# A change to a kernel

A Trainium2 kernel in raw Bass. Each change is traced through the code before it is run; then its result is given, and at the end why.

## The inputs

From the reference program:

~~~python
kernel_name = 'mk_adaln_d1_jaxref_r4_26d60f'
~~~

The reference program's inputs, by name, type and shape:

~~~text
L0_attn_X: float32 [2, 1024, 512]
L0_attn_W_in: float32 [512, 1536]
L0_attn_b_in: float32 [1536]
L0_attn_W_out: float32 [512, 512]
L0_attn_b_out: float32 [512]
L0_attn_gamma: float32 [512]
L0_attn_beta: float32 [512]
L0_ffn_gate_w: float32 [512, 8]
L0_ffn_w_gate: float32 [8, 512, 352]
L0_ffn_w_up: float32 [8, 512, 352]
L0_ffn_w_down: float32 [8, 352, 512]
L0_ffn_sw_gate: float32 [512, 704]
L0_ffn_sw_up: float32 [512, 704]
L0_ffn_sw_down: float32 [704, 512]
L0_c: float32 [2, 512]
L0_wmod: float32 [512, 3072]
~~~

## The kernel

This version passes the check below. Parts that the changes do not touch are left out, as marked.

~~~python
import numpy as np
import concourse.bass as bass
from concourse import mybir
from contextlib import ExitStack
F32, F32R, I32 = mybir.dt.float32, mybir.dt.float32r, mybir.dt.int32
ALU, ACT, AX = mybir.AluOpType, mybir.ActivationFunctionType, mybir.AxisListType
P = 128
B, S, D = 2, 1024, 512
T = B * S
NT = T // P
NB = NT // B
GT = 4
# ... lines 13 to 48 left out
def build(nc, X, W_in, b_in, W_out, b_out, gamma, beta, gate_w, w_gate, w_up, w_down,
# ... lines 50 to 56 left out
    with ctx:
# ... lines 58 to 77 left out
        with ExitStack() as a_phase:
# ... lines 79 to 95 left out
            hz = al("hz", [P, GT, D])
# ... lines 97 to 103 left out
        bc_s = sb("bc_s", [P, B, D])
# ... lines 105 to 109 left out
        bc_sb, bc_cb, bc_g = bc_s, bc_gb, bc_c
# ... lines 111 to 124 left out
        st6 = sb("st6", [P, 6])
        mv1 = sb("mv1", [P, NT, 2])
        mv2 = sb("mv2", [P, NT, 2])
        ve = sb("ve", [P, 3, NT])
        rs = sb("rs", [P, 3, NT])
# ... lines 130 to 178 left out
        with ExitStack() as a_phase:
            al = region(a_phase)
            xring = al("xring", [P, GT, D])
# ... lines 182 to 221 left out
        gbuf = [bc_s[:, 0, :], bc_c[:, 0, :], bc_ga[:, 1, :]]
# ... lines 223 to 228 left out
        both_g, both_u = bc_s[:, 1, :], bc_c[:, 1, :]
# ... lines 230 to 237 left out
        bank = [ctx.enter_context(nc.psum_tensor(f"bank{i}", [P, GN], F32)) for i in range(8)]
        T_BANKS, K_BANKS, V_BANKS, W_BANK, MISC_BANK = (0, 1), (2, 4), (3, 5), 6, 7
# ... lines 240 to 243 left out
        COL_BANK = V_BANKS[1]
# ... lines 245 to 261 left out
        dve_step, pool_step = sem("dve_step"), sem("pool_step")
        sc_ready, first_mm, first_row, spread_mm = sem("sc_ready"), sem("first_mm"), sem("first_row"), sem("spread_mm")
        s0_ready = sem("s0_ready")
# ... lines 265 to 268 left out
        ve1_ready, rs1_ready, x_read = sem("ve1_ready"), sem("rs1_ready"), sem("x_read")
# ... lines 270 to 332 left out
        def _(sp):
# ... lines 334 to 344 left out
            def load_x(n):
                if n >= GT:
                    sp.wait_ge(x_read, n - GT + 1)
                sp.dma_start(xring[:, n % GT, :], tile_rows(X, n % NT)).then_inc(x_in[n % GT], 16)
# ... lines 349 to 476 left out
        def _(pool):
            steps = [0]
            def link(ins):
                steps[0] += 1
                ins.then_inc(pool_step, 1)
                pool.wait_ge(pool_step, steps[0])
# ... lines 483 to 489 left out
            def first_power(t):
                pool.wait_ge(ve1_ready, t + 1)
                pool.tensor_tensor(rs[:, 0, t:t + 1], ve[:, 0, t:t + 1], nhalf[:, 0:1], ALU.pow).then_inc(rs1_ready, 1)
            def second_power(t):
                pool.wait_ge(ve2_ready, t + 1)
                link(pool.tensor_tensor(rs[:, 1, t:t + 1], ve[:, 1, t:t + 1], nhalf[:, 0:1], ALU.pow))
                pool.tensor_tensor(nm2[:, t:t + 1], mv2[:, t, 0:1], rs[:, 1, t:t + 1], ALU.mult).then_inc(rs2_ready, 1)
# ... lines 497 to 500 left out
            def third_power(t):
                pool.wait_ge(ve3_ready, t + 1)
                pool.tensor_tensor(rs[:, 2, t:t + 1], ve[:, 2, t:t + 1], nhalf[:, 0:1], ALU.pow).then_inc(rs3_ready, 1)
# ... lines 504 to 589 left out
        def _(act):
# ... lines 591 to 605 left out
            def normed(t):
# ... lines 607 to 609 left out
                nc.scalar.activation(hz[:, 2 + t % 2, :], hz[:, t % 2, :], ACT.Identity, bias=nm2[:, t:t + 1],
                                     scale=rs[:, 1, t:t + 1]).then_inc(z_ready, 1)
# ... lines 612 to 616 left out
            def k_row(t):
# ... lines 618 to 620 left out
                nc.scalar.activation(ksb[:, t % 2, :], bank[K_BANKS[t % 2]][:, :], ACT.Copy).then_inc(k_copied, 1)
            def k_square(t):
                if t:
                    act.wait_ge(v_sq, t)
                nc.scalar.activation(junk[:, :], bank[K_BANKS[t % 2]][:, :], ACT.Square,
                                     accum_out=nrm[:, t, 0:1]).then_inc(k_sq, 1)
            def v_square(t):
# ... lines 628 to 630 left out
                nc.scalar.activation(junk[:, :], bank[V_BANKS[t % 2]][:, :], ACT.Square,
                                     accum_out=nrm[:, t, 1:2]).then_inc(v_sq, 1)
            def read_misc(name):
# ... lines 634 to 636 left out
                if name == "s1":
                    last = nc.scalar.activation(bc_s[:, 1, :], src, ACT.Copy)
# ... lines 639 to 661 left out
            act.wait_ge(spread_mm, 1)
# ... lines 663 to 668 left out
            act.wait_ge(spread_mm, 4)
            nc.scalar.activation(bc_s[:, 0, :], bank[K_BANKS[0]][:, :], ACT.Copy).then_inc(s0_ready, 1)
# ... lines 671 to 720 left out
            def x_normed(t):
                n = NT + t
                act.wait_ge(x_in[n % GT], 16 * (n // GT + 1))
                nc.scalar.activation(xring[:, n % GT, :], xring[:, n % GT, :], ACT.Identity, bias=nm1[:, t:t + 1],
                                     scale=rs[:, 0, t:t + 1]).then_inc(xh_ready, 1)
# ... lines 726 to 872 left out
                m, half = M_OF[c % NR], half_of(par, last)
                at = c // NR * half
                r = RM[m]
                act.wait_ge(r_mul, 2 * NR * u + c + 1 + 1)
                if c == 0:
                    act.wait_ge(down_mm, CT * u + 1)
                nc.scalar.activation(gtR[0:r, m, at:at + half], gbuf[c % 3][0:r, 0:half], ACT.Copy)\
                    .then_inc(r_hi, 1)
            shared(0)
            s_silu_of(1, 0)
            s_silu_of(1, 1)
            act.wait_ge(lg_ready, 1)
            nc.scalar.activation(sc[:, :, :], sc[:, :, :], ACT.Exp).then_inc(exp_ready, 1)
            s_hi_of(1, 0)
            shared(1)
            shared(2)
            expert_hi(0, 0, 0)
            expert_hi(0, 0, 1)
            shared(3)
            expert_hi(0, 0, 2)
            nc.scalar.preload_act_table(ACT.Silu)
            picked_hi(0, 0, range(CT))
            act.wait_ge(loops_ready, 1)
            more = nc.scalar.value_load(loops[0:1, 0:1], min_val=E // 2 - 1, max_val=ENTRIES // 2 - 1)
            final = nc.scalar.value_load(loops[0:1, 1:2], min_val=E - 2, max_val=ENTRIES - 2)
            def pair(first, last):
                for par in range(2):
                    u = first + par
                    ahead = not (last and par)
                    for c in range(2 * NR):
                        if ahead and c and ROWS_AT[c - 1]:
                            picked_hi(u + 1, 1 - par, ROWS_AT[c - 1])
                        if M_OF[c % NR] == NR - 1:
                            r_both_of(u, par, last, c)
                            if c:
                                r_hi_of(u, par, last, c - 1)
                        r_silu_of(u, par, last, c)
                        if c and M_OF[c % NR] < NR - 1:
                            r_hi_of(u, par, last, c - 1)
                        if ahead and c in EW_AT:
                            expert_hi(u + 1, 1 - par, EW_AT[c])
                        for place in GB_AT[c]:
                            select_gb(u, par, last, place)
                    r_hi_of(u, par, last, 2 * NR - 1)
                    for place in GB_AT[-1]:
                        select_gb(u, par, last, place)
                    if ahead and CTS[1 - par] > DC:
                        picked_hi(u + 1, 1 - par, (DC,))
                    end_copy(u, par, last)
            with act.Fori(0, more) as i:
                pair(2 * i, False)
            pair(final, True)
        @block.vector
        def _(dve):
            steps = [0]
            def link(ins):
                steps[0] += 1
                ins.then_inc(dve_step, 1)
                dve.wait_ge(dve_step, steps[0])
            def shared_in_lo(k):
                dve.wait_ge(sg_hi, k + 1)
                dve.tensor_tensor(sgu[:, 1, k, :], sgraw[:, k, :], sgu[:, 0, k, :].bitcast(F32), ALU.subtract)\
                    .then_inc(sg_lo, 1)
            def shared_down_lo(half):
                dve.wait_ge(sd_hi, half + 1)
                at = slice(half * NS // 2, (half + 1) * NS // 2)
                dve.tensor_tensor(sd[:, 1, at, :], sdraw[:, at, :], sd[:, 0, at, :].bitcast(F32), ALU.subtract)\
                    .then_inc(sd_lo, 1)
                if half:
                    dve.wait_ge(sd_lo, 2)
                    dve.memset(sd[SM[-1]:P, 1, NS - 1, :].bitcast(F32), 0.0).then_inc(sd_lo, 1)
            def statistics(row, mv, ve_col, ready):
                link(dve.bn_stats(st6[:, :], row))
                link(dve.bn_aggr(mv, st6[:, :]))
                dve.tensor_scalar_add(ve_col, mv[:, 1:2], EPS).then_inc(ready, 1)
            def x_statistics(t):
                dve.wait_ge(x_in[t % GT], 16 * (t // GT + 1))
                statistics(xring[:, t % GT, :], mv1[:, t, :], ve[:, 0, t:t + 1], ve1_ready)
            def modulated(t):
                b, row = t // NB, hz[:, t % 2, :]
# ... lines 953 to 959 stand in the diff
                dve.scalar_tensor_tensor(row, xring[:, t % GT, :], mv1[:, t, 0:1], bc_c[:, b, :], ALU.subtract, ALU.mult)\
# ... lines 961 to 967 stand in the diff
            def tokens_lo(t):
                dve.wait_ge(t_hi, t + 1)
                dve.tensor_tensor(tokens(t, 1), chunked(bank[T_BANKS[t % 2]][:, :]), tokens(t, 0).bitcast(F32),
                                  ALU.subtract).then_inc(t_lo, 1)
            def weights_lo(i, chunks=range(DC)):
                for k in chunks:
                    dve.wait_ge(w_hi, DC * i + k + 1)
                    dve.scalar_tensor_tensor(wkv[:, 1, i, k, :], rawkv[i][:, k, :], gb_col[:, 0, k:k + 1],
                                             wkv[:, 0, i, k, :].bitcast(F32), ALU.mult, ALU.subtract).then_inc(w_lo, 1)
            def bias_rows(i):
                dve.wait_ge(bias_hi, i + 1)
                dve.scalar_tensor_tensor((bk, bv)[i][:, :], (bk, bv)[i][:, :].bitcast(F32), nodd[:, :],
                                         bank[(W_BANK, MISC_BANK)[i]][:, :], ALU.mult, ALU.add).then_inc(bias_ready, 1)
            def products(t):
                def pairs(a):
                    return a.rearrange("p (f two) -> p f two", two=2)
                v = bank[V_BANKS[t % 2]]
                dve.wait_ge(k_copied, t + 1)
                dve.wait_ge(v_mm, t + 1)
                if t >= 2:
                    dve.wait_ge(w_mm, t - 1)
                dve.tensor_tensor(prod[:, t % 2, ROT:], v[:, :], ksb[:, t % 2, :], ALU.mult)
                dve.tensor_tensor(pairs(prod[:, t % 2, 0:ROT]), pairs(v[:, 0:ROT])[:, :, ::-1],
                                  pairs(ksb[:, t % 2, 0:ROT]), ALU.mult).then_inc(multiplied, 1)
                dve.wait_ge(multiplied, t + 1)
                if t < GT:
                    dve.wait_ge(misc_read, MISC.index("cos_a") + 1)
                elif t < NB:
                    dve.wait_ge(misc_read, MISC.index("cos_b") + 1)
                def rotary(a):
                    return a.rearrange("p (i f two) -> p i f two", i=2, two=2)
                table = cs[:, t % NB, :, :].unsqueeze(3).to_broadcast([P, 2, P, 2])
                dve.tensor_tensor(rotary(tq[:, t % 2, :]), rotary(prod[:, t % 2, 0:D]), table, ALU.mult)\
                    .then_inc(turned_kv, 1)
            def read_misc(name):
                src = bank[MISC_BANK]
                dve.wait_ge(misc_mm, MISC.index(name) + 1)
                if name == "c1":
                    dve.tensor_scalar_add(bc_c[:, 1, :], src[:, :], 1.0).then_inc(misc_read, 1)
                elif name == "qbias":
                    dve.wait_ge(bias_in, 16)
                    dve.tensor_tensor(q_col[:, 0, :], src[:, 0:DC], b_col[:, :], ALU.add).then_inc(misc_read, 1)
                elif name[0] == "a":
                    b = int(name[1])
                    dve.tensor_scalar_add(a_col[:, b, :], src[:, 0:DC], 0.5).then_inc(misc_read, 1)
                    dve.wait_ge(misc_read, MISC.index(name) + 1)
                    link(dve.tensor_tensor(q_col[:, 1, :], a_col[:, b, :], q_col[:, 0, :], ALU.mult))
                    link(dve.tensor_copy(qah[:, b, 0, :], q_col[:, 1, :]))
                    dve.tensor_tensor(qah[:, b, 1, :], q_col[:, 1, :], qah[:, b, 0, :].bitcast(F32), ALU.subtract)\
                        .then_inc(a_ready, 1)
                    if b:
                        dve.wait_ge(a_ready, B)
                        for i in range(2):
                            src = qah[:, :, i, :].rearrange("p b k -> p k b").unsqueeze(3).to_broadcast([P, DC, B, Q4])
                            last = dve.tensor_copy(qas[:, :, i, :, :], src)
                        last.then_inc(a_ready, 1)
                else:
                    value, gate = mrow[:, 0, :], mrow[:, 1, :]
                    dve.tensor_copy(value, src[:, :]).then_inc(misc_read, 1)
                    dve.wait_ge(misc_read, MISC.index(name) + 1)
                    link(dve.scalar_tensor_tensor(gate, value, -1.0, value, ALU.mult, ALU.max))
                    link(dve.tensor_scalar_max(gate, gate, 0.25))
                    link(dve.tensor_scalar(junk_rows, value, 0.0, 2.0, ALU.is_ge, ALU.mult))
                    link(dve.scalar_tensor_tensor(gate, junk_rows, -1.0, gate, ALU.add, ALU.mult))
                    dve.tensor_scalar_add(value[2 * Q4:3 * Q4, :], value[2 * Q4:3 * Q4, :], 1.0).then_inc(mod_rows, 1)
            def wo_lo_part(k):
                dve.wait_ge(wo_hi, k + 1)
                dve.tensor_tensor(wo[:, 1, k, :], rawo[:, k, :], wo[:, 0, k, :].bitcast(F32), ALU.subtract)\
                    .then_inc(wo_lo, 1)
            def scaled_q_lo(b, k):
                dve.wait_ge(swq_hi, DC * b + k + 1)
                dve.scalar_tensor_tensor(swq[:, 1, k, :], wqT[:, k, :], a_col[:, b, k:k + 1],
                                         swq[:, 0, k, :].bitcast(F32), ALU.mult, ALU.subtract).then_inc(swq_lo, 1)
            junk_rows = bc_ga[:, 0, :]
            dve.wait_ge(consts, 1)
            link(dve.tensor_reduce(rowsel[:, :], ident[:, :].rearrange("p (k r) -> p r k", k=4), AX.X, ALU.add))
            for b in range(B):
                dve.tensor_tensor(pair1[:, b:b + 1], ident[:, Q4 * b:Q4 * b + 1], ident[:, Q4 * b + 1:Q4 * b + 2], ALU.add)
            dve.tensor_tensor(pairs4[:, :], rowsel[:, 0:1], rowsel[:, 1:2], ALU.add)
            link(dve.tensor_scalar_mul(nodd[:, :], rowsel[:, 1:2], -1.0))
            dve.tensor_copy(cntf[:, 0:1], nodd[:, :]).then_inc(marks, 1)
            x_statistics(0)
            dve.wait_ge(first_mm, 2)
            dve.tensor_copy(mrow[:, 1, :], bank[W_BANK][:, :]).then_inc(first_row, 1)
            dve.wait_ge(spread_mm, 2)
            at = B * DC
            dve.tensor_copy(gb_col[:, :, :].rearrange("p i k -> p (i k)"), bank[COL_BANK][:, at:at + 2 * DC])
# ... lines 1055 to 1068 stand in the diff
            dve.wait_ge(table_in, 32)
            dve.tensor_tensor(cos, cos, sin, ALU.mult).then_inc(sincos, 1)
            for t in range(NT):
                if t:
                    products(t - 1)
                    for name in SLOT_B.get(t - 1, ()):
                        if name in BY_VECTOR:
                            read_misc(name)
                if t + 2 < NT:
                    modulated(t + 2)
                if 1 <= t < NT - 1:
                    tokens_lo(t + 1)
                if t + 3 < NT:
                    x_statistics(t + 3)
                if t in (8, 9):
                    wo_lo_part(2 * (t - 8))
                    wo_lo_part(2 * (t - 8) + 1)
                if NB + 2 <= t < NB + 2 + DC:
                    scaled_q_lo(0, t - NB - 2)
            products(NT - 1)
            def m_block(b, i):
                dve.wait_ge(mk_mm, i + 1 if i < DC - 1 else M_BLOCKS)
                dve.scalar_tensor_tensor(m32[:, i, :], bank[M_BANKS[b][i]][:, :], gb_col[:, 0, i:i + 1], bc_ga[:, b, :],
                                         ALU.mult, ALU.mult).then_inc(m32_ready, 1)
            def m_block_lo(b, i):
                dve.wait_ge(m_hi, DC * b + i + 1)
                dve.tensor_tensor(mw[:, b, 1, i, :], m32[:, i, :], mw[:, b, 0, i, :].bitcast(F32), ALU.subtract)\
                    .then_inc(m_lo, 1)
            def m_block_late(i):
                dve.wait_ge(m_out, i + 1)
                dve.tensor_tensor(m_rest(i), m_rest(i), bc_ga[:, 1, :], ALU.mult)\
                    .then_inc(m32_ready, 1)
            def m_block_lo_late(i):
                dve.wait_ge(m_hi, DC + i + 1)
                dve.tensor_tensor(mw[:, 1, 1, i, :], m_rest(i), mw[:, 1, 0, i, :].bitcast(F32), ALU.subtract)\
                    .then_inc(m_lo, 1)
            def y_factors():
                for b in range(B):
                    at = slice(b * Q4, (b + 1) * Q4)
                    dve.tensor_copy(comb_ga[at, :], bc_ga[at, b, :])
                    last = dve.tensor_tensor(comb_s[at, :], bc_s[at, b, :], bc_ga[at, b, :], ALU.mult)
                last.then_inc(st_ready, 1)
                dve.wait_ge(st_ready, 2)
            def y_bias():
                half = B * Q4
                dve.wait_ge(h_mm, 1)
                link(dve.tensor_tensor(junk[:, :], bank[H_BANK][:, :], bout[:, :], ALU.add))
                m_block_lo(0, 3)
                link(dve.tensor_tensor(junk[0:half, :], junk[0:half, :], bank[H_BANK][half:P, :], ALU.add))
                link(dve.tensor_tensor(junk[0:half, :], junk[0:half, :], comb_ga, ALU.mult))
                dve.tensor_tensor(junk[0:half, :], junk[0:half, :], comb_s, ALU.add).then_inc(h32_ready, 1)
            def y_bias_rows():
                dve.wait_ge(bh_hi, 1)
                dve.scalar_tensor_tensor(bh[:, :], bh[:, :].bitcast(F32), nodd[:, :], junk[:, :],
                                         ALU.mult, ALU.add).then_inc(bh_ready, 1)
            def residual_part(t):
                n, b = NT + t, t // NB
                dve.wait_ge(xh_ready, t + 1)
                dve.scalar_tensor_tensor(u_of(t), bc_g[:, b, :], std1[:, t:t + 1], xring[:, n % GT, :],
                                         ALU.add, ALU.mult).then_inc(x_read, 1)
            def second_rows(t):
                j = t % GT
                dve.wait_ge(y_mm, t + 1)
                if t >= GT:
                    dve.wait_ge(x2_out[j], 16 * (t // GT))
                dve.wait_ge(x_read, NT + t + 1)
                if t == FIRST:
                    dve.wait_ge(mk_mm, M_BLOCKS + DC)
                dve.scalar_tensor_tensor(rows_of(t), u_of(t), mv1[:, t, 0:1], bank[Y_BANKS[t % 2]][:, :],
                                         ALU.add, ALU.add).then_inc(x2_ready, 1)
                dve.wait_ge(x2_ready, t + 1)
                statistics(rows_of(t), mv2[:, t, :], ve[:, 2, t:t + 1], ve3_ready)
            def ffn_rows(t):
                j, b = t % GT, t // NB
                dve.wait_ge(rs3_ready, t + 1)
                if t >= GT:
                    dve.wait_ge(h2_out[j], 16 * (t // GT))
                    dve.wait_ge(t2_mm, t - GT + 1)
                link(dve.scalar_tensor_tensor(hx_of(t), rows_of(t), mv2[:, t, 0:1], bc_cb[:, b, :],
                                              ALU.subtract, ALU.mult))
                dve.scalar_tensor_tensor(hx_of(t), hx_of(t), rs[:, 2, t:t + 1], bc_sb[:, b, :],
                                         ALU.mult, ALU.add).then_inc(h2_ready, 1)
            def tokens2_lo(t):
                dve.wait_ge(t2_hi, t + 1)
                dve.tensor_tensor(tokens(t, 1), chunked(bank[T2_BANKS[t % 2]][:, :]), tokens(t, 0).bitcast(F32),
                                  ALU.subtract).then_inc(t2_lo, 1)
            def s_mul_of(g, m):
                n = NS * g + m
                r = SM[m]
                dve.wait_ge(s_silu, n + 1)
                up = bank[gate_banks(g, m)[0]][r:P, :] if r == P // 2 else bank[gate_banks(g, m)[1]][0:r, :]
                dve.tensor_tensor(gbuf_of(n)[0:r, :], gbuf_of(n)[0:r, :], up, ALU.mult)\
                    .then_inc(s_mul, 1)
            def s_lo_of(g, m):
                n = NS * g + m
                r = SM[m]
                dve.wait_ge(s_hi, n + 1)
                to = gtS[:, m, 1, :] if r == P else gtS[r:P, m, 0, :]
                dve.tensor_tensor(to, gbuf_of(n)[0:r, :], gtS[0:r, m, 0, :].bitcast(F32), ALU.subtract)\
                    .then_inc(s_lo, 1)
            dve.wait_ge(ga_in, 16)
            for b in range(B):
                link(dve.tensor_tensor(bc_g[:, b, :], bc_c[:, b, :], bc_ga[:, b, :], ALU.mult))
            dve.scalar_tensor_tensor(nm1[:, :], mv1[:, :, 0], -1.0, rs[:, 0, :], ALU.mult, ALU.mult)
            dve.reciprocal(std1[:, :], rs[:, 0, :]).then_inc(st_ready, 1)
            dve.wait_ge(st_ready, 1)
            m_block(0, 0)
            y_factors()
            m_block_lo(0, 0)
# ... lines 1178 to 1184 stand in the diff
            dve.wait_ge(bout_in, 16)
            y_bias()
# ... lines 1187 to 1199 stand in the diff
                if t == NB - 2:
                    for i in range(DC):
                        m_block_late(i)
                if t - 1 in Y_CHUNKS:
                    s_lo_of(0, Y_CHUNKS[t - 1])
                ffn_rows(t)
                if t == NB - 2:
                    for i in range(DC):
                        m_block_lo_late(i)
                if t < DC:
                    shared_in_lo(t)
                if t in Y_CHUNKS:
                    s_mul_of(0, Y_CHUNKS[t])
            def one_hots(first, n):
                for i in range(first, min(first + n, PAIRS)):
                    k, t, at = i // NT, i % NT, i % HOTS
                    if i >= HOTS:
                        dve.wait_ge(hot_mm, i - HOTS + 1)
                    col = sl[:, k, t, :]
                    dve.tensor_scalar(hot_row[:, at, :], iota_c[:, 0:P], rr[:, k, t, :], None, ALU.is_equal)
                    dve.tensor_scalar(hot_col[:, at, 0, :], iota_c[:, 0:COLS], col, id1[:, t:t + 1], ALU.is_equal, ALU.mult)
                    dve.tensor_scalar(hot_col[:, at, 1, :], iota_c[:, 0:COLS], col, wt_hi[:, k, t, :].bitcast(F32),
                                      ALU.is_equal, ALU.mult)
                    dve.tensor_scalar(hot_col[:, at, 2, :], iota_c[:, 0:COLS], col, wt_lo[:, k, t, :],
                                      ALU.is_equal, ALU.mult).then_inc(hot_ready, 1)
            def shared(g):
                for m in range((DC, 2, 0, 0)[g], NS):
                    s_mul_of(g, m)
                    if m > (DC, 0, 0, 0)[g]:
                        s_lo_of(g, m - 1)
                    if not g and m == DC:
                        tokens2_lo(NT - 2)
                        tokens2_lo(NT - 1)
                    if g == 1 and m < NS - 1:
                        if m == 2:
                            slot_counts()
                            expert_order()
                        elif m == 3:
                            slot_entries()
                            row_ranks()
                        else:
                            row_entries()
                    if g == 2 and m < NS - 1:
                        one_hots(HOTS * (m + 2), HOTS)
                    if g == 3 and m < 2:
                        one_hots(HOTS * (9 + m), HOTS)
                    if g == 3 and m == 2:
                        columns()
                s_lo_of(g, NS - 1)
                if not g:
                    shared_down_lo(0)
                    shared_down_lo(1)
                if g == 1:
                    slots()
            def shared_rows(g, tiles=range(GT)):
                b = g // (NG // B)
                for j in tiles:
                    t = GT * g + j
                    dve.wait_ge(s_down_mm, t + 1)
                    link(dve.tensor_tensor(srow[:, t % 2, :], s_down_bank(t)[:, :], bc_gb[:, b, :], ALU.mult))
                    dve.wait_ge(x2_in[t % 2], 16 * (t // 2 + 1))
                    dve.tensor_tensor(xrow[:, t % 2, :], xrow[:, t % 2, :], srow[:, t % 2, :], ALU.add).then_inc(s_row, 1)
            full_e = [P, NT, E]
            def gate_scores():
                dve.wait_ge(lg_mm, NG)
                link(dve.tensor_copy(lg[:, :, :], bank[LG_BANK][:, :].rearrange("p (t e) -> p t e", t=NT)[:, :, 0:E]))
                link(dve.tensor_reduce(mx[:, 0, :, 0], lg[:, :, :], AX.X, ALU.max))
                dve.tensor_tensor(sc[:, :, :], lg[:, :, :], mx[:, 0, :, :].to_broadcast(full_e), ALU.subtract)\
                    .then_inc(lg_ready, 1)
            def highest_score():
                dve.wait_ge(exp_ready, 1)
                dve.wait_ge(tab_ready, 1)
                link(dve.tensor_reduce(mx[:, 0, :, 0], sc[:, :, :], AX.X, ALU.add))
                link(dve.reciprocal(mx[:, 1, :, 0], mx[:, 0, :, 0]))
                link(dve.tensor_tensor(sc[:, :, :], sc[:, :, :], mx[:, 1, :, :].to_broadcast(full_e), ALU.mult))
                top(0)
                link(dve.scalar_tensor_tensor(sc[:, :, :], oh[:, 0, :, :], -2.0, sc[:, :, :], ALU.mult, ALU.add))
            def second_score():
                top(1)
                dve.tensor_tensor(both[:, :, :], oh[:, 0, :, :], oh[:, 1, :, :], ALU.add).then_inc(both_ready, 1)
# ... lines 1280 to 1299 left out
            def expert_order():
                count = upto[:, 1, NT - 1, :]
                key, rank, lower, place = [order[:, i, :] for i in range(4)]
                link(dve.scalar_tensor_tensor(key, count, float(E), iota8[:, 0, :], ALU.mult, ALU.subtract))
# ... lines 1304 to 1309 left out
                for r in range(2 * WIDE, E):
                    link(dve.tensor_single_scalar(key, rank, float(r), ALU.is_ge))
                    link(dve.tensor_tensor(place, place, key, ALU.subtract))
            def slot_entries():
# ... lines 1314 to 1327 left out
                link(dve.tensor_tensor(first, until, more, ALU.subtract))
                link(dve.tensor_tensor(first, first, place, ALU.subtract))
# ... lines 1330 to 1352 left out
            def row_ranks():
                link(dve.tensor_tensor(upto[:, 0, :, :], upto[:, 1, :, :], upto[:, 0, :, :], ALU.subtract))
# ... lines 1355 to 1359 left out
            def slots():
# ... lines 1361 to 1379 left out
                dve.tensor_tensor(flat(wt_lo), flat(wt), flat(wt_hi).bitcast(F32), ALU.subtract).then_inc(slots_ready, 1)
# ... lines 1381 to 1396 left out
            def expert_lo(w, par, q):
                slot = (par + q) % 2
                dve.wait_ge(ew_hi, 3 * w + q + 1)
                if q < 2:
                    raw, packed = raw_columns(slot), packed_columns(ew[par])
                    dve.tensor_tensor(whole_columns(ew[par], 1, q), raw[:, :, 0:WHOLE],
                                      whole_columns(ew[par], 0, q).bitcast(F32), ALU.subtract)
                    dve.tensor_tensor(packed[:, :, q * P + LAST:(q + 1) * P], raw[:, :, H - EXTRA:H],
                                      packed[:, :, q * P + REST:q * P + LAST].bitcast(F32), ALU.subtract)
                    last = dve.tensor_tensor(packed[:, :, 2 * P + q * REST:2 * P + (q + 1) * REST],
                                             raw[:, :, WHOLE:WHOLE + REST],
                                             packed[:, :, q * P:q * P + REST].bitcast(F32), ALU.subtract)
                else:
                    full = H // P * D
                    for r, at, n in ((P, 0, full), (RM[-1], full, D)):
                        last = dve.tensor_tensor(down_columns(ew[par], 1, r, at, n), ewst[0:r, slot, at:at + n],
                                                 down_columns(ew[par], 0, r, at, n).bitcast(F32), ALU.subtract)
                last.then_inc(ew_lo, 1)
            def picked_lo(w, par, steps):
                for s in steps:
# ... lines 1417 to 1420 left out
                    dve.tensor_tensor(ht[par][:, 1, at[0], at[1]], src, ht[par][:, 0, at[0], at[1]].bitcast(F32),
                                      ALU.subtract).then_inc(rt_lo, counted(s, CTS[par]))
            def turn_columns(w, par):
                dve.tensor_copy(wc[:, par, :, :], w01[:, :, bass.ds(w * CT, CT)]).then_inc(wc_ready, 1)
            def select_gb(u, par, last, place):
                n = tiles_of(par, last)
                if place >= n:
                    return
                j = J_OFS[n][place]
                dve.wait_ge(gs_ready, CT * u + place + counted(place, n))
                dve.scalar_tensor_tensor(gsel[:, j, :], bc_gb[:, 0, :], wc[:, par, 0, j:j + 1], gsel[:, j, :],
                                         ALU.mult, ALU.add).then_inc(gsel_ready, counted(place, n))
            def summed(dst, both, at, par, last, c):
                half = half_of(par, last)
                rest = bank[REST_BANKS[(par + c // NR) % 2]]
                dve.tensor_tensor(dst[0:REST, 0:half], both[0:REST, 0:half], rest[at:at + REST, 0:half], ALU.add)
                return dve.tensor_tensor(dst[REST:LAST, 0:half], both[REST:LAST, 0:half], both[LAST:P, 0:half], ALU.add)
            def r_mul_of(u, par, last, c):
                half, m, n = c // NR, M_OF[c % NR], half_of(par, last)
                r = RM[m]
                up = bank[UP_BANKS[c % 2]]
                if m == NR - 1:
                    dve.wait_ge(r_lo, 2 * NR * u + max(c - 2, 0) + 1)
                    dve.wait_ge(r_both, 4 * u + 2 * half + 1)
                    summed(gbuf[c % 3], both_g, 0, par, last, c).then_inc(r_sum, 1)
                    dve.wait_ge(r_both, 4 * u + 2 * half + 2)
                    up = both_u
                    summed(up, up, REST, par, last, c).then_inc(r_sum, 1)
                    dve.wait_ge(r_sum, 4 * u + 2 * half + 2)
                dve.wait_ge(r_silu, 2 * NR * u + c + 1)
                dve.tensor_tensor(gbuf[c % 3][0:r, 0:n], gbuf[c % 3][0:r, 0:n], up[0:r, 0:n], ALU.mult)\
                    .then_inc(r_mul, 1)
            def r_lo_of(u, par, last, c):
                m, half = M_OF[c % NR], half_of(par, last)
                r, at = RM[m], slice(c // NR * half, (c // NR + 1) * half)
                dve.wait_ge(r_hi, 2 * NR * u + c + 1)
                whole = slice(at.start, min(at.stop, GN))
                n = whole.stop - whole.start
                end = dve.tensor_tensor(gtR[0:r, m, LO_AT + whole.start:LO_AT + whole.stop], gbuf[c % 3][0:r, 0:n],
                                         gtR[0:r, m, whole].bitcast(F32), ALU.subtract)
                if at.stop == CAP:
                    end = dve.tensor_tensor(gtR[0:r, m, CAP:LO_AT], gbuf[c % 3][0:r, n:half],
                                             gtR[0:r, m, GN:CAP].bitcast(F32), ALU.subtract)
                end.then_inc(r_lo, 1)
            def expert_rows(u, par, last, place):
                n = tiles_of(par, last)
                j = J_OFS[n][place]
                r, rows = CR[j], bank[DOWN_BANKS[(par + place) % 2]]
                dve.wait_ge(down_mm, CT * u + place + counted(place, n) + 1)
                dve.wait_ge(gsel_ready, CT * u + place + counted(place, n))
                if place == 0:
                    dve.wait_ge(added, u + 1)
                if j == CT - 1:
                    dve.wait_ge(end_copied, u + 2)
                    dve.tensor_tensor(y[0:r, j, :], rows[0:r, :], y[r:2 * r, j, :], ALU.add).then_inc(end_summed, 2)
                    dve.wait_ge(end_summed, u + 2)
                    rows = y[:, j, :]
                dve.tensor_tensor(y[0:r, j, :], rows[0:r, :], gsel[0:r, j, :], ALU.mult)\
                    .then_inc(y_ready, counted(place, n))
            shared(0)
            s_mul_of(1, 0)
            s_mul_of(1, 1)
            gate_scores()
            dve.wait_ge(gb_in, 16)
            shared_rows(0, (0,))
            highest_score()
            shared_rows(0, (1, 2))
            second_score()
            shared_rows(0, (3,))
            s_lo_of(1, 0)
            shared(1)
            shared_rows(1, (0, 1))
            one_hots(0, HOTS)
            entry_experts()
            shared_rows(1, (2, 3))
            one_hots(HOTS, HOTS)
            shared(2)
            shared_rows(2, (0, 1))
            one_hots(HOTS * 7, HOTS)
            shared_rows(2, (2, 3))
            one_hots(HOTS * 8, HOTS)
            expert_lo(0, 0, 0)
            expert_lo(0, 0, 1)
            shared(3)
# ... lines 1505 to 1512 stand in the diff
            more = nc.vector.value_load(loops[0:1, 0:1], min_val=E // 2 - 1, max_val=ENTRIES // 2 - 1)
            final = nc.vector.value_load(loops[0:1, 1:2], min_val=E - 2, max_val=ENTRIES - 2)
            def pair(first, last):
                for par in range(2):
                    u = first + par
                    ahead = not (last and par)
                    for c in range(2 * NR):
                        if ahead and c and ROWS_AT[c - 1]:
                            picked_lo(u + 1, 1 - par, ROWS_AT[c - 1])
                        r_mul_of(u, par, last, c)
                        if c:
                            r_lo_of(u, par, last, c - 1)
                        if ahead and c in EW_AT:
                            expert_lo(u + 1, 1 - par, EW_AT[c])
                        if c in (DC - 2, DC):
                            select_gb(u, par, last, c // 2 - 1)
                    r_lo_of(u, par, last, 2 * NR - 1)
                    for place in range(tiles_of(par, last)):
                        expert_rows(u, par, last, place)
                        if place == 1 and ahead:
                            turn_columns(u + 1, 1 - par)
                        select_gb(u, par, last, place + 2)
                        if ahead and place == 1 and CTS[1 - par] > DC:
                            picked_lo(u + 1, 1 - par, (DC,))
            with dve.Fori(0, more) as i:
                pair(2 * i, False)
            pair(final, True)
        @block.tensor
        def _(pe):
            def product3(dst, a, b, first, last):
                nc.tensor.matmul(dst, a[0], b[0], start=first, stop=False)
                nc.tensor.matmul(dst, a[0], b[1], start=False, stop=False)
                return nc.tensor.matmul(dst, a[1], b[0], start=False, stop=last)
            def quarter(ap, k):
                return ap[k * Q4:(k + 1) * Q4, :]
            def keep_busy(times):
                for _ in range(times):
                    nc.tensor.matmul(bank[K_BANKS[1]][:, 0:P], ident[:, :], ident[:, :], start=True, stop=True)
            def columns_of(rows, n, at):
                nc.tensor.transpose(bank[COL_BANK][:, at:at + n], rows[0:n, :], ident[0:n, 0:n]).then_inc(spread_mm, 1)
            def first_rows():
                for k in range(DC):
                    pe.wait_ge(early_in[k], 16)
                    for i, to in enumerate((MISC_BANK, W_BANK)):
                        last = nc.tensor.matmul(quarter(bank[to], (k + 2 * i) % DC), scw[:, k, :, :].rearrange("p b r -> p (b r)"),
                                                early[:, k, i * D:(i + 1) * D], start=True, stop=True)
                        if k == DC - 1:
                            last.then_inc(first_mm, 1)
            def spread_row(to, b, i):
                at = b * Q4 // B
                return nc.tensor.matmul(bank[to][:, :], rowsel[:, at:at + 1].to_broadcast([P, P]), mrow[:, i, :],
                                        start=True, stop=True)
            def bias_row(i):
                to = bank[(W_BANK, MISC_BANK)[i]]
                pe.wait_ge(kv_in[i], 32)
                for k in range(DC):
                    nc.tensor.matmul(quarter(to, k), gb_col[:, 1, k:k + 1].to_broadcast([P, Q4]), rawkv[i][:, k, :],
                                     start=True, stop=k > 0)
                pe.wait_ge(brow_in, 16)
                nc.tensor.matmul(quarter(to, 0), ones[0:1, 0:Q4], brow[:, (1 + i) * D:(2 + i) * D],
                                 start=False, stop=True).then_inc(bias_mm, 1)
            def transposes(t):
                pe.wait_ge(z_ready, t + 1)
                if t >= 2:
                    pe.wait_ge(t_lo, t - 1)
                for k in range(DC):
                    last = nc.tensor.transpose(bank[T_BANKS[t % 2]][:, k * P:(k + 1) * P],
                                               hz[:, 2 + t % 2, k * P:(k + 1) * P], ident[:, :])
                last.then_inc(t_mm, 1)
            def kv_matmul(t, i):
                to = bank[(K_BANKS, V_BANKS)[i][t % 2]][:, :]
                if t >= 2:
                    pe.wait_ge((k_sq, v_sq)[i], t - 1)
                if i == 0:
                    pe.wait_ge(t_lo, t + 1)
                for k in range(DC):
                    if t == 0:
                        pe.wait_ge(w_lo, DC * i + k + 1)
                    product3(to, [tokens(t, s)[:, k, :] for s in range(2)], [wkv[:, s, i, k, :] for s in range(2)],
                             k == 0, False)
# ... lines 1593 to 1692 left out
            for i in (1, 0):
                spread_row((K_BANKS, V_BANKS)[i][0], 0, i).then_inc(spread_mm, 1)
# ... lines 1695 to 1964 left out
~~~

## The check

Each version is built for the chip and then run in the instruction-level simulator with its race detector on. The run must end, and the outputs must be finite and agree with the reference within bounds. A version can fail by a data race, a semaphore race, a deadlock, NaN or inf, wrong values, a read of memory that it has not written, or a refusal by the build. The simulator fills memory that was never written with NaN and refuses most reads of bytes that still belong to an earlier tile. The race detector takes semaphore waits and drains, with what follows from them, as order. Queue order serves between TensorE's matmuls and transposes, except in the row-tile case below; on another engine it does not order a compute instruction's write after an earlier compute instruction's read, whatever the distance. It also counts as data races, when nothing orders them, two engines on one PSUM bank and 32-partition quadrant, reads included; two matmuls from different row tiles of one tiling mode into one bank and quadrant; and two Pool instructions in which different Q7 cores both read or both write the same 16 partitions, the cores being counted from each operand's start partition. A wait on an engine's compute instruction covers its earlier compute instructions. Most reads of SBUF or PSUM bytes last written under another tensor's name are refused, padding included.

## Change 1, to the kernel above

~~~diff
--- before.py
+++ after.py
@@ -953,7 +953,7 @@
                 dve.wait_ge(rs1_ready, t + 1)
                 if t >= 2:
                     dve.wait_ge(z_ready, t - 1)
-                if t == 0:
+                if t == 1:
                     dve.wait_ge(s0_ready, 1)
                 if t == NB:
                     dve.wait_ge(misc_read, MISC.index("c1") + 1)
@@ -961,7 +961,19 @@
                     .then_inc(x_read, 1)
                 dve.wait_ge(x_read, t + 1)
                 link(dve.scalar_tensor_tensor(row, row, rs[:, 0, t:t + 1], bc_s[:, b, :], ALU.mult, ALU.add))
-                link(dve.bn_stats(st6[:, :], row))
+                statistics_of_h(t)
+            def modulated_first():
+                row = hz[:, 0, :]
+                dve.wait_ge(rs1_ready, 1)
+                dve.tensor_scalar(row, xring[:, 0, :], mv1[:, 0, 0:1], rs[:, 0, 0:1], ALU.subtract, ALU.mult).then_inc(x_read, 1)
+                dve.wait_ge(spread_mm, 3)
+                dve.wait_ge(x_read, 1)
+                link(dve.scalar_tensor_tensor(row, bank[V_BANKS[0]][:, :], 1.0, row, ALU.add, ALU.mult))
+                dve.wait_ge(spread_mm, 4)
+                link(dve.tensor_tensor(row, row, bank[K_BANKS[0]][:, :], ALU.add))
+                statistics_of_h(0)
+            def statistics_of_h(t):
+                link(dve.bn_stats(st6[:, :], hz[:, t % 2, :]))
                 link(dve.bn_aggr(mv2[:, t, :], st6[:, :]))
                 dve.tensor_scalar_add(ve[:, 1, t:t + 1], mv2[:, t, 1:2], EPS)
                 dve.tensor_scalar_mul(mv2[:, t, 0:1], mv2[:, t, 0:1], -1.0).then_inc(ve2_ready, 1)
@@ -1055,14 +1067,13 @@
             dve.tensor_copy(b_col[:, 2:4], bank[COL_BANK][:, at + 2 * DC:at + 2 * DC + 2]).then_inc(gb_ready, 1)
             dve.wait_ge(gb_ready, 1)
             x_statistics(1)
-            dve.wait_ge(spread_mm, 3)
+            modulated_first()
             link(dve.tensor_scalar_add(bc_c[:, 0, :], bank[V_BANKS[0]][:, :], 1.0))
-            modulated(0)
             weights_lo(0)
             x_statistics(2)
             tokens_lo(0)
+            modulated(1)
             bias_rows(0)
-            modulated(1)
             weights_lo(1)
             bias_rows(1)
             tokens_lo(1)
@@ -1178,7 +1189,9 @@
             m_block(0, 1)
             read_misc("a1")
             m_block_lo(0, 1)
+            residual_part(0)
             m_block(0, 2)
+            residual_part(1)
             scaled_q_lo(1, 0)
             m_block_lo(0, 2)
             m_block(0, 3)
@@ -1187,13 +1200,12 @@
             scaled_q_lo(1, 1)
             y_bias_rows()
             scaled_q_lo(1, 2)
-            residual_part(0)
             scaled_q_lo(1, 3)
             dve.wait_ge(cb_in, 16)
             dve.wait_ge(sb_in, 16)
             for t in range(NT):
                 second_rows(t)
-                if t + 1 < NT:
+                if t and t + 1 < NT:
                     residual_part(t + 1)
                 if t >= 2:
                     tokens2_lo(t - 2)
@@ -1505,8 +1517,8 @@
             expert_lo(0, 0, 2)
             for s in range(CT):
                 picked_lo(0, 0, (s,))
-                if s < 2:
-                    shared_rows(3, (s,))
+                if s in (1, 2):
+                    shared_rows(3, (s - 1,))
             shared_rows(3, (2, 3))
             turn_columns(0, 0)
             dve.wait_ge(loops_ready, 1)
~~~

### Trace

1. Hunks in order.
- H1: in `modulated`, `dve.wait_ge(s0_ready, 1)` moves from t == 0 to t == 1. Touches `s0_ready`, `bc_s[:, 0, :]`.
- H2: the tail of `modulated` becomes `statistics_of_h(t)`. New `modulated_first` writes `hz[:, 0, :]`, reads `xring[:, 0, :]`, `mv1`, `rs`, `bank[V_BANKS[0]]` (bank 3) and `bank[K_BANKS[0]]` (bank 2), waits on `rs1_ready`, `spread_mm` 3 and 4, `x_read` 1, and increments `x_read`, `dve_step`.
- H3: `dve.wait_ge(spread_mm, 3)` and `modulated(0)` go; `modulated_first()` comes before the `bc_c[:, 0, :]` write; `modulated(1)` moves ahead of `bias_rows(0)`.
- H4: `residual_part(0)` and `residual_part(1)` move up among the `m_block` calls. Touches `u_of`, `xring`, `bc_g`, `std1`, `xh_ready`, `x_read`.
- H5: the old `residual_part(0)` goes; the loop skips `residual_part(1)`.
- H6: `shared_rows(3, (0,))` and `(1,)` move from s = 0, 1 to s = 1, 2.

2. Which increment of `spread_mm` belongs to which bank? `for i in (1, 0): spread_row((K_BANKS, V_BANKS)[i][0], 0, i).then_inc(spread_mm, 1)` writes bank 3 first, bank 2 second. The old VectorE code waited for 3 before reading bank 3, and ScalarE waits for 4 before reading bank 2. So 3 means bank 3 written, 4 means bank 2 written. Both new waits match the banks read after them, and the TensorE write is ordered before each read.

3. Arithmetic of `modulated_first`. Old: (x − mean)·c, then ·rs + s, with c = bank 3 + 1 (`tensor_scalar_add(bc_c[:, 0, :], bank[V_BANKS[0]][:, :], 1.0)`) and s = bank 2 (the ScalarE copy into `bc_s[:, 0, :]`). New: (x − mean)·rs, then (bank 3 + 1)·row, then row + bank 2. The product is the same up to rounding order.

4. Operand legality and inputs. Each new instruction takes at most one tensor input from PSUM, which is the limit the Trainium skill's page "PSUM — Partial Sum Buffer" gives for VectorE. The two pointer scalars `mv1[:, 0, 0:1]` and `rs[:, 0, 0:1]` are both fp32 tiles. `mv1[:, 0, :]` is written by the linked `bn_aggr` in `x_statistics(0)`, `xring[:, 0, :]` is covered by its `x_in[0]` wait of 16, and `rs[:, 0, 0:1]` by `rs1_ready` 1. The three writes of `row` are chained by `x_read` 1 and two `link` waits. `st6` was last read by a linked `bn_aggr` in `x_statistics(1)`. All of these close.

5. Bank 3: who else touches it? The `bc_c[:, 0, :]` write now follows `modulated_first`, which has waited for `spread_mm` 3, so the removed wait is replaced. Both readers are VectorE. The next TensorE write is `kv_matmul(0, 1)`, which waits `w_lo` 5 and up, incremented by `weights_lo(1)`, later on VectorE than both reads. That wait covers them.

6. Bank 2: two readers after the same increment. ScalarE has
`act.wait_ge(spread_mm, 4)` then `nc.scalar.activation(bc_s[:, 0, :], bank[K_BANKS[0]][:, :], ACT.Copy).then_inc(s0_ready, 1)`.
VectorE now has
`dve.wait_ge(spread_mm, 4)` then `link(dve.tensor_tensor(row, row, bank[K_BANKS[0]][:, :], ALU.add))`.
Both read all 128 partitions of bank 2, so all four quadrants. Is either ordered behind the other?
- VectorE after ScalarE: this needs a wait on `s0_ready` or on a later ScalarE increment. `s0_ready` is now awaited only in `modulated(1)`, after the read. The VectorE waits ahead of the read are `consts`, `x_in`, `first_mm` 2, `spread_mm` 2 to 4, `gb_ready` 1, `rs1_ready` 1, `x_read` 1 and `dve_step`. `gb_ready` 1, `x_read` and `dve_step` are VectorE's own. `rs1_ready` comes from `first_power(0)` on Pool behind `ve1_ready`. `spread_mm` 4 is the increment that the ScalarE copy itself waits for, so it cannot imply that the copy has finished.
- ScalarE after VectorE: the line directly before the copy is the `spread_mm` wait. Lines 663 to 668 are left out; the diff leaves them unchanged, and in the passing version the VectorE results of tile 0 (`x_read`, `ve2_ready`) came behind `s0_ready`, so an earlier ScalarE wait on them would have been a cycle. `dve_step` is waited on only in `link` in the printed code.
The same skill page states that ScalarE reading with VectorE reading one bank and quadrant collides, reads against reads included, and the check counts it as a data race. Neither read is ordered after the other on any schedule.

7. Bank 2's next writer. `kv_matmul(0, 0)` waits `t_lo` 1 and `w_lo` 1. These come from `tokens_lo(0)` and `weights_lo(0)`, both after the VectorE read, so that read is covered. The ScalarE copy was formerly covered through `s0_ready` in `modulated(0)`. Now `tokens_lo(0)` waits `t_hi` 1 and `transposes(0)` waits `z_ready` 1, a ScalarE increment from `normed`; its call site is left out. If issued after the copy it covers it.

8. H1 and H3 for `modulated(1)`. It reads `bc_s[:, 0, :]` behind `s0_ready` 1 and `bc_c[:, 0, :]` behind the linked write. `rs1_ready` 2 needs `ve1_ready` 2 from `x_statistics(1)`, already issued. `x_read` counts: 1 from `modulated_first`, 2 from `modulated(1)`, t + 1 for t = 2 to 15, ending at 16. `load_x(4)` waits 1 and `load_x(5)` waits 2, as before. The swap with `bias_rows(0)` touches no shared buffer; the Pool order of `first_power(1)` is left out.

9. H4 and H5. `residual_part(0)` gives `x_read` 17, `residual_part(1)` gives 18, and the loop issues t + 1 = 2 to 15 for t = 1 to 14, ending at 32. `second_rows(0)` waits 17, `second_rows(1)` waits 18, `second_rows(15)` waits 32. `std1` and `bc_g` are written before `dve.wait_ge(st_ready, 1)`. The waits `xh_ready` 1 and 2 now stand before `m_block(0, 2)` and `scaled_q_lo(1, 0)`. A cycle would need `x_normed(0)` or `x_normed(1)` to sit behind a ScalarE wait on those; the ScalarE order and the definition of `u_of` are left out. This place lies well after step 6 in any case.

10. H6. With s = 1, 2 the tiles are j = 0, 1, so t = 12, 13, followed by `shared_rows(3, (2, 3))` for t = 14, 15. The `s_row` order is unchanged. `picked_hi(0, 0, range(CT))` waits on lines left out. Both calls need CT of at least 3; `EW_AT`, `CT` and their values are not printed, while `select_gb(u, par, last, place + 2)` and `CTS[1 - par] > DC` point to a larger count.

11. Weighing. The fault in step 6 stands on printed lines, holds on every schedule and occurs at tile 0, before the places left open in steps 7, 9 and 10. Values, counts and operands close. The forecast is a failure by a PSUM bank conflict on bank 2 between the ScalarE copy into `bc_s[:, 0, :]` and the VectorE add in `modulated_first`, reported as a data race.

Verdict before the run: it fails with a data race (chance of passing: 6 in 100).

### Result

The version failed with a data race.

~~~text
PsumBankConflict: PSUM bank conflict (core 0): DVE READ(bank2) and the earlier Activation READ(bank2) both use PSUM bank 2, partitions 0-31, and nothing orders them: the earlier instruction is Activation instruction #4 and engine DVE is only synchronized with Activation instructions through #3.
Prior Instruction I-1048 : ACT Activation wait:S[spread_mm]>=4 out=[dt.float32@bc_s_set:[[1024, 128], [1, 512]]] in=[dt.float32@bank2_set:[[512, 128], [1, 512]], 0, 1, 0] func=ActivationFunctionType.Copy  update:S[s0_ready]++1
Current Instruction I-2104 : DVE TensorTensor wait:S[spread_mm]>=4 out=[dt.float32@hz_set:[[2048, 128], [1, 512]]] in=[dt.float32@hz_set:[[2048, 128], [1, 512]], dt.float32@bank2_set:[[512, 128], [1, 512]]] op=AluOpType.add  update:S[dve_step]++1
  Fil
~~~

## Trying a fix

Step 6 found this: Activation I-1048 is the ScalarE copy into `bc_s[:, 0, :]`, DVE I-2104 the add in `modulated_first`, both reading bank 2 behind `spread_mm` 4. VectorE must wait on `s0_ready` 1 instead, which orders the reads and also implies the matmul. The message ends cut.

~~~diff
--- before.py
+++ after.py
@@ -970,5 +970,5 @@
                 dve.wait_ge(x_read, 1)
                 link(dve.scalar_tensor_tensor(row, bank[V_BANKS[0]][:, :], 1.0, row, ALU.add, ALU.mult))
-                dve.wait_ge(spread_mm, 4)
+                dve.wait_ge(s0_ready, 1)
                 link(dve.tensor_tensor(row, row, bank[K_BANKS[0]][:, :], ALU.add))
                 statistics_of_h(0)
~~~

`s0_ready` 1 comes with the end of the ScalarE copy, so the add on bank 2 follows that read, and TensorE's next write there stays behind both. No count changes, and the earlier version waited for `s0_ready` at tile 0 too, so no new cycle is likely. The remaining risk is a fault hidden so far: the early `residual_part` calls depend on left-out lines for `u_of` and the ScalarE order of `xh_ready`. A pass is more likely than not. Chance of passing: 79 in 100.

The patched version passed the check.

The pass confirms the order on bank 2 and that the earlier `residual_part` calls, where the forecast leaned on left-out lines, raise no fault here; it was not run on a chip. This cures the fault. "VectorE must wait on `s0_ready` 1" is too strong: a ScalarE copy held behind the VectorE read is ordered too. The patch takes back one part of the change: the add waits for the ScalarE copy again, while the two instructions on `row` before it still do not. The `s0_ready` wait in `modulated(1)` is now redundant.

## Why change 1 failed

Two engines on one PSUM bank and quadrant need order between them, reads against reads included: the check says so, and so does the Trainium skill's page "PSUM — Partial Sum Buffer". Before the change VectorE took the row from `bc_s` in SBUF behind `s0_ready`, and no printed VectorE line names `K_BANKS`. A chip would be harmed where the reads overlap: that page reports error status 1004 and mostly wrong data for colliding readers (not run here).

The trace in hindsight. Step 6 decided it, and it holds. It rested on left-out ScalarE lines for one direction of order; the message settles that nothing orders the pair.

Steps 7 to 10 rested on left-out call order, `u_of` and `CT`. The patched version's simulator pass settles 8 to 10 as no fault for the check. The doubt of step 7, the ScalarE copy against `kv_matmul(0, 0)`, is closed there on printed lines: the `s0_ready` wait precedes `weights_lo(0)`, which gives the `w_lo` that the matmul waits for.

To carry over. When a change makes VectorE read a PSUM bank directly in place of ScalarE's SBUF copy of it, check whether the copy still runs and whether both readers wait only on the same TensorE increment. Two reads of one bank and quadrant by different engines need order between them, from a direct wait or from a chain of waits.
